# A change to a kernel

A Trainium2 kernel in raw Bass. Each change is traced through the code before it is run; then its result is given, and at the end why.

## The inputs

From the reference program:

~~~python
kernel_name = 'mk_seq_preln_d1_jaxref_r8_ed78f1'
_drawn_inputs = setup_inputs
def setup_inputs(seed: int=0):
    np.random.seed(seed)
    _w = jnp.asarray
    def _L0_attn_setup():
        import jax, jax.numpy as jnp
        import numpy as np
        N_HEAD = 16
        key = jax.random.key(seed)
        ks = jax.random.split(key, 5)
        B, T, C = (4, 128, 128)
        d = C // N_HEAD
        x = jax.random.normal(ks[0], (B, T, C), dtype=jnp.float32)
        w_attn = jax.random.normal(ks[1], (C, 3 * C), dtype=jnp.float32) * 0.02
        w_proj = jax.random.normal(ks[2], (C, C), dtype=jnp.float32) * 0.02
        embk = 0.02 * jax.random.normal(ks[3], (T, d), dtype=jnp.float32)
        embv = 0.02 * jax.random.normal(ks[4], (T, d), dtype=jnp.float32)
        return {'x': x, 'w_attn': w_attn, 'w_proj': w_proj, 'embk': embk, 'embv': embv}
    _L0_attn_in = _L0_attn_setup()
    def _L0_ffn_setup():
        import jax, jax.numpy as jnp
        import numpy as np
        DIM = 128
        INTER = 128
        N_EXPERTS = 8
        TOPK = 2
        N_SHARED = 2
        key = jax.random.key(seed)
        ks = jax.random.split(key, 10)
        s = 0.02
        return {'x': jax.random.normal(ks[0], (4, 256, DIM), dtype=jnp.float32), 'gate_w': jax.random.normal(ks[1], (N_EXPERTS, DIM), dtype=jnp.float32) * s, 'gate_bias': jax.random.normal(ks[2], (N_EXPERTS,), dtype=jnp.float32) * s, 'w1': jax.random.normal(ks[3], (N_EXPERTS, INTER, DIM), dtype=jnp.float32) * s, 'w3': jax.random.normal(ks[4], (N_EXPERTS, INTER, DIM), dtype=jnp.float32) * s, 'w2': jax.random.normal(ks[5], (N_EXPERTS, DIM, INTER), dtype=jnp.float32) * s, 'sw1': jax.random.normal(ks[6], (N_SHARED * INTER, DIM), dtype=jnp.float32) * s, 'sw3': jax.random.normal(ks[7], (N_SHARED * INTER, DIM), dtype=jnp.float32) * s, 'sw2': jax.random.normal(ks[8], (DIM, N_SHARED * INTER), dtype=jnp.float32) * s}
    _L0_ffn_in = _L0_ffn_setup()
    _d = {'L0_attn_x': _L0_attn_in['x'], 'L0_attn_w_attn': _L0_attn_in['w_attn'], 'L0_attn_w_proj': _L0_attn_in['w_proj'], 'L0_attn_embk': _L0_attn_in['embk'], 'L0_attn_embv': _L0_attn_in['embv'], 'L0_ffn_gate_w': _L0_ffn_in['gate_w'], 'L0_ffn_gate_bias': _L0_ffn_in['gate_bias'], 'L0_ffn_w1': _L0_ffn_in['w1'], 'L0_ffn_w3': _L0_ffn_in['w3'], 'L0_ffn_w2': _L0_ffn_in['w2'], 'L0_ffn_sw1': _L0_ffn_in['sw1'], 'L0_ffn_sw3': _L0_ffn_in['sw3'], 'L0_ffn_sw2': _L0_ffn_in['sw2']}
    _x0 = _d['L0_attn_x']
    _d['L0_attn_x'] = jax.random.normal(jax.random.fold_in(jax.random.key(seed), 1), (8, 512, 128), dtype=_x0.dtype)
    del _x0
    return _d
def setup_inputs(seed=0):
    import zlib
    import numpy as np
    out = dict(_drawn_inputs(seed))
    spreads = {}
    factors = {'L0_attn_w_attn': 8.0,
     'L0_attn_w_proj': 8.0,
     'L0_attn_embk': 8.0,
     'L0_attn_embv': 8.0,
     'L0_ffn_gate_w': 8.0,
     'L0_ffn_gate_bias': 8.0,
     'L0_ffn_w1': 8.0,
     'L0_ffn_w3': 8.0,
     'L0_ffn_w2': 8.0,
     'L0_ffn_sw1': 6.881,
     'L0_ffn_sw3': 6.836,
     'L0_ffn_sw2': 6.84}
    for name, (base, spread) in spreads.items():
        noise = np.random.default_rng([zlib.crc32(name.encode()), seed]).standard_normal(out[name].shape)
        drawn = base * np.exp(spread * noise) if base else spread * noise
        out[name] = jnp.asarray(drawn.astype(out[name].dtype))
    for name, factor in factors.items():
        out[name] = (out[name] * factor).astype(out[name].dtype)
    return out
~~~

## The kernel

This version passes the check below. Parts that the changes do not touch are left out, as marked.

~~~python
from contextlib import ExitStack
import numpy as np
import concourse.bass as bass
from concourse import mybir
F32 = mybir.dt.float32
BF16 = mybir.dt.bfloat16
ALU = mybir.AluOpType
ACT = mybir.ActivationFunctionType
AX = mybir.AxisListType
P = 128
B, T, C = 8, 512, 128
H, D = 16, 8
NI = T // P
NREL = 128
TILES = B * NI
SCALE = 1.0 / np.sqrt(np.float32(D))
EPS = 1e-5
BIG = 1e30
GB = 2
G = B // GB
NH = GB * H
QUADS = NH // 4
Q_PART = [0, 0, 1, 1, 2, 0]
K_PART = [0, 1, 0, 1, 0, 2]
NPART = len(Q_PART)
KR = D * NPART
VD = D + 1
E = 8
TOPK = 2
NSH = 2
CH = 512
GI = G * NI
NQ = GI * QUADS
NEAR = 5
RSLOTS = 5
WSLOTS = 8
PROBS = 5
MINS = 32
MISC = 3
HEADS_OF = [4, 2, 1, 1]
UNITS = [(q, w) for q in range(NQ) for w in range(4 // HEADS_OF[q // QUADS % NI])]
NU = len(UNITS)
FIRST = [UNITS.index((q, 0)) for q in range(NQ)] + [NU]
def row(q):
    return q // QUADS % NI
def last(q):
    return FIRST[q + 1] - 1
def heads_before(m):
    return sum(HEADS_OF[row(q)] for q, w in UNITS[:m])
HEADS_BEFORE = [heads_before(m) for m in range(NU + 1)]
def rel_slots():
    at = []
    for q in range(NQ):
        ahead = 5 if row(q) == 0 else 6
        at.append(max(0, FIRST[q] - ahead, *at[-1:]))
    return at
REL_SLOT = rel_slots()
RVN = 4
AV_LAG = 5
RV_TAIL = (7, 8, 9, 10)
def rv_slot(e, c):
    if e + 1 < GI:
        return last(QUADS * (e + 1) + (3 if row(QUADS * (e + 1)) == 0 else 1) + c) + AV_LAG
    return NU - 1 + RV_TAIL[c]
SLOTS = rv_slot(GI - 1, RVN - 1) + 14
def schedule():
    due = []
    for q in range(NQ):
        due.append((REL_SLOT[q], 1, ("rel", q)))
        due.append((last(q) + AV_LAG, 0, ("av", q)))
    for e in range(GI):
        for c in range(RVN):
            due.append((rv_slot(e, c), 2, ("rv", e, c)))
        for n, op in enumerate((("yt", e, 0), ("yt", e, 1), ("yb", e), ("pj", e))):
            due.append((rv_slot(e, RVN - 1) + (2, 3, 5, 7)[n], 3, op))
    due.sort(key=lambda d: d[:2])
    ops = [[] for m in range(SLOTS)]
    bank, before, holder = {}, {}, [None] * MISC
    free = [0] * MISC
    late = {}
    for m in range(SLOTS):
        for item in [d for d in due if d[0] <= m]:
            slot, rank, (kind, *what) = item
            line = "post" if rank == 3 else kind
            if late.get(line) == m or (kind == "rel" and m and any(op[0] == "rel" for op in ops[m])):
                continue
            use, hold = (kind, *what), 1 if kind in ("rel", "yb") else 2
            if kind == "av":
                use, hold = ("av", what[0] // 4), (last(what[0] + 3) + AV_LAG - m + 2 if what[0] % 4 == 0 else 0)
            if kind == "rv":
                use, hold = ("rv", what[0]), (rv_slot(what[0], RVN - 1) - m + 2 if what[1] == 0 else 0)
            if use not in bank:
                n = min(range(MISC), key=lambda k: (free[k], k))
                if free[n] > m and m:
                    late[line] = m
                    continue
                bank[use] = n
                if holder[n] is not None:
                    before[use] = holder[n]
                holder[n], free[n] = use, m + hold
            ops[m].append((kind, *what))
            due.remove(item)
    assert not due
    return ops, bank, before
OPS, BANK, BEFORE = schedule()
SLOT_OF = {op: m for m in range(SLOTS) for op in OPS[m]}
REL_AT = [SLOT_OF["rel", q] for q in range(NQ)]
READ_AT = [max(REL_AT[q] + 3, FIRST[max(q - NEAR + 1, 0)]) if REL_AT[q] else 0 for q in range(NQ)]
def on_act(m):
    q, w = UNITS[m]
    return row(q) > 0 and w % 2 == 1
COPIES = {flag: [0] + [sum(on_act(n) == flag for n in range(m + 1)) for m in range(NU)] for flag in (True, False)}
def wait(engine, signal, n):
    if n > 0:
        engine.wait_ge(signal, n)
def qkv_part(nc, t, x, w_attn, w_proj, e_k, e_k127, e_k127h, e_v, e_v127, part_of_row, qk_rows, v_dram, w_slots):
    with ExitStack() as ctx:
        sb = lambda name, shape, dt: ctx.enter_context(nc.sbuf_tensor(name, shape, dt))
        sem = lambda name: ctx.enter_context(nc.semaphore(name))
        ps = lambda name, shape: ctx.enter_context(nc.psum_tensor(name, shape, F32))
        GT = GB * NI
        w_sb = sb("w_attn_sb", [P, 3 * C], F32)
        xs = sb("xs", [P, TILES, C], F32)
        sq = sb("sq", [P, GT, C], F32)
        stat = sb("stat", [P, 5, TILES], F32)
        rstd = sb("rstd", [P, TILES], F32)
        xnT = sb("xnT", [P, 2, GT * P], F32)
        parts = sb("parts", [P, 2, 2, 3, GT * P], BF16)
        k32 = sb("k32", [P, 2, GT * P], F32)
        rest = sb("rest", [P, 2, 2, GT * P], F32)
        vg = sb("vg", [P, 2, GT, H, VD], F32)
        ek = sb("ek", [KR, NREL], F32)
        ekr = sb("ekr", [KR, 2, NREL], F32)
        ekp = sb("ekp", [KR, 3, NREL], BF16)
        k127 = sb("k127", [KR, 1], F32)
        k127h = sb("k127h", [P, 1], F32)
        nk127h = sb("nk127h", [P, 1], F32)
        eps = sb("eps", [P, 1], F32)
        v127 = sb("v127", [P, C], F32)
        rowsel = sb("rowsel", [KR, 3], F32)
        xT_ps = ps("xT_ps", [P, 2, 512])
        q_ps = ps("q_ps", [P, 2, 512])
        k_ps = ps("k_ps", [P, 2, 512])
        v_ps = ps("v_ps", [P, 2, 512])
        w_in = sem("w_in")
        vec_in = sem("vec_in")
        tab_in = sem("tab_in")
        wp_in = sem("wp_in")
        bias_done = sem("bias_done")
        id_done = sem("id_done")
        x_in = [sem(f"x_in{g}") for g in range(G)]
        sum_done = sem("sum_done")
        xc_done = sem("xc_done")
        sq_done = sem("sq_done")
        ssq_done = sem("ssq_done")
        sd_done = sem("sd_done")
        rstd_done = sem("rstd_done")
        xn_done = sem("xn_done")
        xT_ready = sem("xT_ready")
        xnT_done = sem("xnT_done")
        q_ready = sem("q_ready")
        k_ready = sem("k_ready")
        v_ready = sem("v_ready")
        p1_done = sem("p1_done")
        k32_done = sem("k32_done")
        rest_done = sem("rest_done")
        p2_done = sem("p2_done")
        p3_done = sem("p3_done")
        vg_done = sem("vg_done")
        out_done = [sem(f"out_done{n}") for n in range(2)]
        tab = sem("tab")
        ones_done = sem("ones_done")
        mask_done = sem("mask_done")
        mask_out = sem("mask_out")
        x_tiles = x.rearrange("b (i p) c -> p (b i) c", p=P)
        NOUT = 2 * NPART + 1
        block = ctx.enter_context(nc.Block())
        @block.sync
        def _(sp):
            def load_x(g):
                lot = slice(g * GT, (g + 1) * GT)
                sp.dma_start(xs[:, lot, :], x_tiles[:, lot, :]).then_inc(x_in[g], 16)
# ... lines 183 to 260 left out
            def stats(g):
                lot = slice(g * GT, (g + 1) * GT)
                act.wait_ge(xc_done, g + 1)
                wait(act, ssq_done, g)
                nc.scalar.activation(sq[:, :, :], xs[:, lot, :], ACT.Square).then_inc(sq_done, 1)
                act.wait_ge(ssq_done, g + 1)
                act.wait_ge(bias_done, 1)
                nc.scalar.activation(stat[:, 4, lot], stat[:, 2, lot], ACT.Sqrt, bias=eps[:, 0:1],
                                     scale=1.0 / C).then_inc(sd_done, 1)
            def copy_turned(g):
                h = g % 2
                wait(act, v_ready, g - 1)
                for n in range(2):
                    act.wait_ge(xT_ready, 2 * g + 1 + n)
                    nc.scalar.activation(xnT[:, h, n * 512:(n + 1) * 512], xT_ps[:, n, :], ACT.Copy).then_inc(xnT_done, 1)
# ... lines 276 to 298 left out
        def _(dve):
# ... lines 300 to 348 left out
                dve.wait_ge(tab, 6)
                nc.vector.tensor_tensor(ekp[:, 2, :], ekr[:, 1, :], ekp[:, 1, :], ALU.subtract).then_inc(tab, 1)
                dve.wait_ge(tab, 7)
                nc.vector.tensor_scalar(ekr[:, 0, :], ekp[:, 0, :], rowsel[:, 0:1], None, ALU.mult).then_inc(tab, 1)
                dve.wait_ge(tab, 8)
                nc.vector.scalar_tensor_tensor(out=ekr[:, 1, :], in0=ekp[:, 1, :], scalar=rowsel[:, 1:2],
                                               in1=ekr[:, 0, :], op0=ALU.mult, op1=ALU.add).then_inc(tab, 1)
                dve.wait_ge(tab, 9)
                nc.vector.scalar_tensor_tensor(out=t["te"][0:KR, :], in0=ekp[:, 2, :], scalar=rowsel[:, 2:3],
                                               in1=ekr[:, 1, :], op0=ALU.mult, op1=ALU.add).then_inc(tab, 1)
            nc.vector.memset(eps[:, :], EPS)
            dve.wait_ge(vec_in, 16 * 2)
            nc.vector.tensor_scalar(nk127h[:, :], k127h[:, :], -1.0, None, ALU.mult).then_inc(bias_done, 1)
            stats(0)
            for g in range(G):
                if g + 1 < G:
                    stats(g + 1)
                else:
                    tables()
                split(g)
def attention_part(nc, t, x, qk_rows, v_dram, w_slots, x1_dram):
    with ExitStack() as ctx:
        sb = lambda name, shape, dt: ctx.enter_context(nc.sbuf_tensor(name, shape, dt))
        ps = lambda name, shape: ctx.enter_context(nc.psum_tensor(name, shape, F32))
        sem = lambda name: ctx.enter_context(nc.semaphore(name))
        ident, te, tv, wp, qkb, near = t["ident"], t["te"], t["tv"], t["wp"], t["qkb"], t["near"]
        vb = sb("vb", [P, 2, GB * NI, H * VD], F32)
        xr = sb("xr", [P, 2, GB, C], F32)
        relS = sb("relS", [P, RSLOTS, 2, P, 2], F32)
        nmin = sb("nmin", [P, MINS], F32)
        prob = sb("prob", [P, PROBS, T], F32)
        pT = sb("pT", [P, 2, 4, T], F32)
        ptmp = sb("ptmp", [P, 4, P], F32)
        pcT = sb("pcT", [P, 2, P, NH], F32)
        y = sb("y", [P, 2, GB, T], F32)
        rvn = sb("rvn", [P, NH, D], F32)
        rden = sb("rden", [P, 2, 4, 4], F32)
        ysum = sb("ysum", [P, 2, H, D], F32)
        yn = sb("yn", [P, GB, C], F32)
        ynT = sb("ynT", [P, GB, P], F32)
        x1 = sb("x1", [P, 2, GB, C], F32)
        qk_ps = ps("qk_ps", [P, 3, 512])
        tp_ps = ps("tp_ps", [P, 2, 512])
        misc_ps = ps("misc_ps", [P, MISC, 512])
        qkb_in = [sem(f"qkb_in{n}") for n in range(QUADS)]
        v_in = [sem(f"v_in{n}") for n in range(2)]
        xr_in = [sem(f"xr_in{n}") for n in range(2)]
        x1_out = [sem(f"x1_out{n}") for n in range(2)]
        w_out = [sem(f"w_out{n}") for n in range(WSLOTS)]
        near_in = [sem(f"near_in{n}") for n in range(NEAR)]
        rel_ready = sem("rel_ready")
        rel_done = sem("rel_done")
        qk_ready = sem("qk_ready")
        min_done = sem("min_done")
        exp_done = sem("exp_done")
        tp_ready = sem("tp_ready")
        pTa_done = sem("pTa_done")
        pTv_done = sem("pTv_done")
        ptmp_done = sem("ptmp_done")
        pc_done = sem("pc_done")
        av_done = sem("av_done")
        av_copied = sem("av_copied")
        rv_ready = sem("rv_ready")
        rvn_done = sem("rvn_done")
        yt_ready = sem("yt_ready")
        rden_done = sem("rden_done")
        ysum_done = sem("ysum_done")
        yn_done = sem("yn_done")
        yb_ready = sem("yb_ready")
        ynT_done = sem("ynT_done")
        pj_ready = sem("pj_ready")
        x1_done = sem("x1_done")
        x_tiles = x.rearrange("b (i p) c -> p b i c", p=P)
        x1_tiles = x1_dram.rearrange("b (i p) c -> p b i c", p=P)
        def wait_copied(engine, m):
            wait(engine, pTa_done, COPIES[True][m + 1])
            wait(engine, pTv_done, COPIES[False][m + 1])
        READ = {
            "rel": lambda q: (rel_done, q + 1),
            "av": lambda n: (av_copied, n + 1),
            "rv": lambda e: (rvn_done, e + 1),
            "yt": lambda e, b: (ysum_done, GB * e + b + 1),
            "yb": lambda e: (ynT_done, e + 1),
            "pj": lambda e: (x1_done, e + 1),
        }
        def take(pe, *use):
            if use in BEFORE:
                kind, *what = BEFORE[use]
                pe.wait_ge(*READ[kind](*what))
            return misc_ps[:, BANK[use], :]
        def misc(*use):
            return misc_ps[:, BANK[use], :]
        with nc.Block() as block:
            @block.sync
            def _(sp):
                def load_qk(g, u):
                    if g:
                        sp.wait_ge(qk_ready, last(GI // G * QUADS * (g - 1) + QUADS * (NI - 1) + u) + 1)
                    b, h = divmod(4 * u, H)
                    src = qk_rows[:, :, h:h + 4, g * GB + b, :, :].rearrange("r d h k t -> (r d) h (k t)")
                    dst = qkb[0:KR, 4 * u:4 * u + 4, :, :].rearrange("p h k t -> p h (k t)")
                    sp.dma_start(dst, src).then_inc(qkb_in[u], 16)
                def load_v(g):
                    if g >= 2:
                        sp.wait_ge(av_done, NI * QUADS * (g - 1))
                    sp.dma_start(vb[:, g % 2, :, :], v_dram[:, g * GB * NI:(g + 1) * GB * NI, :]).then_inc(v_in[g % 2], 16)
                def put_rel(q):
                    k = q % WSLOTS
                    sp.wait_ge(rel_done, q + 1)
                    if q >= WSLOTS:
                        sp.wait_ge(near_in[(q - WSLOTS) % NEAR], 16 * ((q - WSLOTS) // NEAR + 1))
                    whole = w_slots[k]
                    pitch = 4 * P * 2
                    dst = bass.AP(whole.tensor, whole.offset + 2, [[pitch + 2, P], [2 * P * 2, 2], [1, 2 * P]])
                    sp.dma_start(dst, relS[:, q % RSLOTS, :, :, :].rearrange("p a j h -> p a (j h)")).then_inc(w_out[k], 16)
                def get_near(q):
                    k = q % WSLOTS
                    c = P if row(q) == 0 else 0
                    sp.wait_ge(w_out[k], 16 * (q // WSLOTS + 1))
                    if q >= NEAR:
                        sp.wait_ge(min_done, HEADS_BEFORE[FIRST[q - NEAR + 1]])
                    sp.dma_start(near[:, q % NEAR, :, 2 * P + c:4 * P, :].rearrange("p a c h -> p a (c h)"),
                                 w_slots[k][:, :, c:2 * P, :].rearrange("p a c h -> p a (c h)")
                                 ).then_inc(near_in[q % NEAR], 16)
                def load_residual(e):
                    g, i = divmod(e, NI)
                    wait(sp, x1_done, e - 1)
                    sp.dma_start(xr[:, e % 2, :, :], x_tiles[:, g * GB:(g + 1) * GB, i, :]).then_inc(xr_in[e % 2], 16)
                def store(e):
                    g, i = divmod(e, NI)
                    sp.wait_ge(x1_done, e + 1)
                    sp.dma_start(x1_tiles[:, g * GB:(g + 1) * GB, i, :], x1[:, e % 2, :, :]).then_inc(x1_out[e % 2], 16)
                for u in range(3):
                    load_qk(0, u)
                for m in range(SLOTS):
                    for q in range(NQ):
                        if READ_AT[q] == m > 0:
                            get_near(q)
                    for q in range(NQ):
                        if REL_AT[q] == m:
                            put_rel(q)
                        if REL_AT[q] == m == 0:
                            if q + 3 < QUADS:
                                load_qk(0, q + 3)
                            if q:
                                get_near(q - 1)
                    if m == 0:
                        get_near(REL_AT.count(0) - 1)
                        for u in range(REL_AT.count(0) + 2, QUADS):
                            load_qk(0, u)
                        load_v(0)
                    for q in range(NQ):
                        if m == last(q) + 1 and row(q) == NI - 1 and q // QUADS // NI + 1 < G:
                            load_qk(q // QUADS // NI + 1, q % QUADS)
                        if m == last(q) + 8 and q % (NI * QUADS) == 0 and q // QUADS // NI + 1 < G:
                            load_v(q // QUADS // NI + 1)
                    for e in range(GI):
                        if m == SLOT_OF["yt", e, 0]:
                            load_residual(e)
                        if m == SLOT_OF["pj", e] + 3:
                            store(e)
                assert SLOT_OF["pj", GI - 1] + 3 < SLOTS
                for n in range(2):
                    sp.wait_ge(x1_out[n], 16 * GI // 2)
            @block.gpsimd
            def _(pool):
                def near_probs(q):
                    e, u = divmod(q, QUADS)
                    i = row(q)
                    wait_copied(pool, last(q))
                    if u == 0 and e >= 2:
                        pool.wait_ge(rv_ready, RVN * (e - 1))
                    dst = pcT[:, e % 2, :, 4 * u:4 * u + 4].rearrange("p t h -> p h t")
                    if i == 0:
                        nc.gpsimd.tensor_copy(dst, pT[:, q % 2, :, 0:P]).then_inc(pc_done, 1)
                        return
                    near_q = q - QUADS * (e // NI + 1)
                    wait(pool, pc_done, q)
                    nc.gpsimd.affine_select(out=ptmp[:, :, :], in_=pT[:, q % 2, :, (i - 1) * P:i * P],
                                            compare_op=ALU.is_gt, fill=0.0, base=0, pattern=[[0, 4], [-1, P]],
                                            channel_multiplier=1).then_inc(ptmp_done, 1)
                    pool.wait_ge(ptmp_done, near_q + 1)
                    nc.gpsimd.tensor_tensor(dst, ptmp[:, :, :], pT[:, q % 2, :, i * P:(i + 1) * P],
                                            ALU.add).then_inc(pc_done, 1)
                for q in range(NQ):
                    near_probs(q)
            @block.tensor
            def _(pe):
                def rel(q):
                    e, u = divmod(q, QUADS)
                    i = row(q)
                    if i == 0:
                        pe.wait_ge(qkb_in[u], 16 * (e // NI + 1))
                    bank = take(pe, "rel", q)
                    for h in range(4):
                        ins = nc.tensor.matmul(bank[:, h * P:(h + 1) * P], qkb[:, 4 * u + h, 0, i * P:(i + 1) * P],
                                               te[:, :], start=True, stop=True)
                    ins.then_inc(rel_ready, 1)
                def qk(m):
                    q, w = UNITS[m]
                    i, u = row(q), q % QUADS
                    wide = (i + 1) * P
                    wait(pe, exp_done, m - 2)
                    for h in range(HEADS_OF[i]):
                        n = 4 * u + HEADS_OF[i] * w + h
                        ins = nc.tensor.matmul(qk_ps[:, m % 3, h * wide:(h + 1) * wide],
                                               qkb[:, n, 0, i * P:(i + 1) * P], qkb[:, n, 1, 0:wide],
                                               start=True, stop=True)
                    ins.then_inc(qk_ready, 1)
                def tp(m):
                    q, w = UNITS[m]
                    i = row(q)
                    if m >= 2:
                        wait_copied(pe, m - 2)
                    pe.wait_ge(exp_done, m + 1)
                    for n in range(HEADS_OF[i] * (i + 1)):
                        ins = nc.tensor.transpose(tp_ps[:, m % 2, n * P:(n + 1) * P],
                                                  prob[:, m % PROBS, n * P:(n + 1) * P], ident[:, :])
                    ins.then_inc(tp_ready, 1)
                def av(q):
                    e, u = divmod(q, QUADS)
                    g, i = divmod(e, NI)
                    b, a = divmod(u, 4)
                    if a == 0:
                        take(pe, "av", q // 4)
                    if i == 0 and u == 0:
                        pe.wait_ge(v_in[g % 2], 16 * (g // 2 + 1))
                    bank = misc("av", q // 4)
                    wait_copied(pe, last(q))
                    for j in range(i + 1):
                        for h in range(4):
                            n = 4 * a + h
                            ins = nc.tensor.matmul(bank[32 * h:32 * h + VD, a * P:(a + 1) * P],
                                                   vb[:, g % 2, b * NI + j, n * VD:(n + 1) * VD],
                                                   pT[:, q % 2, h, j * P:(j + 1) * P],
                                                   start=(a == 0 and j == 0), stop=(a == 3 and j == i),
                                                   skip_group_check=True)
                    ins.then_inc(av_done, 1)
                def rv(e, c):
                    if c == 0:
                        pe.wait_ge(pc_done, QUADS * (e + 1))
                        take(pe, "rv", e)
                    bank = misc("rv", e)
                    lot = 32 // RVN
                    for a in range(lot * c, lot * (c + 1)):
                        for tq in range(4):
                            tau = 32 * tq + a
                            ins = nc.tensor.matmul(bank[32 * tq:32 * tq + NH, a * D:(a + 1) * D], pcT[:, e % 2, tau, :],
                                                   tv[:, tau, :], start=True, stop=True)
                    ins.then_inc(rv_ready, 1)
                def yt(e, b):
                    pe.wait_ge(av_copied, GB * e + b + 1)
                    bank = take(pe, "yt", e, b)
                    for u in range(4):
                        ins = nc.tensor.transpose(bank[:, u * P:(u + 1) * P], y[:, e % 2, b, u * P:(u + 1) * P],
                                                  ident[:, :])
                    ins.then_inc(yt_ready, 1)
                def yb(e):
                    pe.wait_ge(yn_done, GB * (e + 1))
                    bank = take(pe, "yb", e)
                    for b in range(GB):
                        ins = nc.tensor.transpose(bank[:, b * P:(b + 1) * P], yn[:, b, :], ident[:, :])
                    ins.then_inc(yb_ready, 1)
                def pj(e):
                    pe.wait_ge(ynT_done, e + 1)
                    bank = take(pe, "pj", e)
                    for b in range(GB):
                        ins = nc.tensor.matmul(bank[:, b * C:(b + 1) * C], ynT[:, b, :], wp[:, :], start=True, stop=True)
                    ins.then_inc(pj_ready, 1)
                do = {"rel": rel, "av": av, "rv": rv, "yt": yt, "yb": yb, "pj": pj}
                for kind, *what in OPS[0]:
                    do[kind](*what)
                for m in range(SLOTS):
                    if m < NU:
                        qk(m)
                    if 0 <= m - 3 < NU:
                        tp(m - 3)
                    for kind, *what in OPS[m] if m else []:
                        do[kind](*what)
            @block.scalar
            def _(act):
                def rel_copy(q):
                    act.wait_ge(rel_ready, q + 1)
                    if q >= RSLOTS:
                        k = q - RSLOTS
                        act.wait_ge(w_out[k % WSLOTS], 16 * (k // WSLOTS + 1))
                    nc.scalar.activation(relS[:, q % RSLOTS, :, :, :].rearrange("p a j h -> p a h j"),
                                         misc("rel", q).rearrange("p (a h j) -> p a h j", a=2, h=2),
                                         ACT.Copy).then_inc(rel_done, 1)
                def pT_copy(m):
                    q, w = UNITS[m]
                    i = row(q)
                    n, wide = HEADS_OF[i], (i + 1) * P
                    act.wait_ge(tp_ready, m + 1)
                    wait(act, av_done, q - 1)
                    wait(act, pc_done, q - 1)
                    nc.scalar.activation(pT[:, q % 2, n * w:n * (w + 1), 0:wide],
                                         tp_ps[:, m % 2, 0:n * wide].rearrange("p (h s) -> p h s", h=n),
                                         ACT.Copy).then_inc(pTa_done, 1)
                def exp(m):
                    i = row(UNITS[m][0])
                    wide = (i + 1) * P
                    wait(act, tp_ready, m - PROBS + 1)
                    act.wait_ge(min_done, HEADS_BEFORE[m + 1])
                    for h in range(HEADS_OF[i]):
                        k = HEADS_BEFORE[m] + h
                        ins = nc.scalar.activation(prob[:, m % PROBS, h * wide:(h + 1) * wide],
                                                   qk_ps[:, m % 3, h * wide:(h + 1) * wide], ACT.Exp,
                                                   bias=nmin[:, k % MINS:k % MINS + 1], scale=-1.0)
                    ins.then_inc(exp_done, 1)
                def av_copy(n):
                    e, b = divmod(n, GB)
                    act.wait_ge(av_done, 4 * n + 4)
                    if e >= 2:
                        act.wait_ge(yt_ready, n - 2 * GB + 1)
                    nc.scalar.activation(y[:, e % 2, b, :], misc("av", n), ACT.Copy).then_inc(av_copied, 1)
                def turned_copy(e):
                    act.wait_ge(yb_ready, e + 1)
                    wait(act, pj_ready, e)
                    nc.scalar.activation(ynT[:, :, :], misc("yb", e)[:, 0:GB * P].rearrange("p (b t) -> p b t", b=GB),
                                         ACT.Copy).then_inc(ynT_done, 1)
                for kind, q in OPS[0]:
                    rel_copy(q)
                for m in range(SLOTS):
                    if 0 <= m - 4 < NU and on_act(m - 4):
                        pT_copy(m - 4)
                    if m < NU:
                        exp(m)
                    for kind, *what in OPS[m] if m else []:
                        if kind == "rel":
                            rel_copy(*what)
                        if kind == "av" and what[0] % 4 == 3:
                            av_copy(what[0] // 4)
                        if kind == "yb":
                            turned_copy(*what)
            @block.vector
            def _(dve):
                def pT_copy(m):
                    q, w = UNITS[m]
                    i = row(q)
                    n, wide = HEADS_OF[i], (i + 1) * P
                    dve.wait_ge(tp_ready, m + 1)
                    wait(dve, av_done, q - 1)
                    wait(dve, pc_done, q - 1)
                    nc.vector.tensor_copy(pT[:, q % 2, n * w:n * (w + 1), 0:wide],
                                          tp_ps[:, m % 2, 0:n * wide].rearrange("p (h s) -> p h s", h=n)
                                          ).then_inc(pTv_done, 1)
                def scores_min(m):
                    q, w = UNITS[m]
                    i = row(q)
                    wide = (i + 1) * P
                    dve.wait_ge(qk_ready, m + 1)
                    if w == 0:
                        dve.wait_ge(near_in[q % NEAR], 16 * (q // NEAR + 1))
                    for h in range(HEADS_OF[i]):
                        k = HEADS_BEFORE[m] + h
                        a, r = divmod(HEADS_OF[i] * w + h, 2)
                        scores = qk_ps[:, m % 3, h * wide:(h + 1) * wide]
                        nc.vector.tensor_tensor_reduce(out=scores, in0=scores, in1=near[:, q % NEAR, a, 4 * P - wide:4 * P, r],
                                                       scale=1.0, scalar=3e38, op0=ALU.add, op1=ALU.min,
                                                       accum_out=nmin[:, k % MINS:k % MINS + 1]).then_inc(min_done, 1)
                def near_values(e):
                    dve.wait_ge(rv_ready, RVN * (e + 1))
                    wait(dve, ysum_done, GB * e)
                    nc.vector.transpose(rvn[:, :, :].rearrange("p n d -> p d n"),
                                        misc("rv", e)[:, 0:32 * D].rearrange("p (t d) -> p d t", d=D)).then_inc(rvn_done, 1)
# ... lines 715 to 730 left out
                def residual(e):
                    dve.wait_ge(xr_in[e % 2], 16 * (e // 2 + 1))
                    dve.wait_ge(pj_ready, e + 1)
                    wait(dve, x1_out[e % 2], 16 * (e // 2))
                    nc.vector.tensor_tensor(x1[:, e % 2, :, :],
                                            misc("pj", e)[:, 0:GB * C].rearrange("p (b c) -> p b c", b=GB),
                                            xr[:, e % 2, :, :], ALU.add).then_inc(x1_done, 1)
                for m in range(SLOTS):
                    if 0 <= m - 4 < NU and not on_act(m - 4):
                        pT_copy(m - 4)
                    if m < NU:
                        scores_min(m)
                    for kind, *what in OPS[m - 1] if m else []:
                        if kind == "rv" and what[1] == RVN - 1:
                            near_values(what[0])
                        if kind == "yt":
# ... lines 747 to 749 left out
def expert_part(nc, t, x1_dram, gate_w, gate_bias, w1, w3, w2, out):
    NM = NSH + E
    with ExitStack() as ctx:
        sb = lambda name, shape, dt: ctx.enter_context(nc.sbuf_tensor(name, shape, dt))
        signals = []
        def sem(name):
            signals.append(ctx.enter_context(nc.semaphore(name)))
            return signals[-1]
        ps = lambda name, shape: ctx.enter_context(nc.psum_tensor(name, shape, F32))
        CT = CH // P
        NG = 4
        LT = TILES // NG
        TURNS = 2
        CHUNKS = TILES // CT // TURNS
        NY = E + 1
        AC = 1 + CT * E
# ... lines 766 to 794 left out
        w_in = ctx.enter_context(nc.semaphore("w2_in"))
        x1_in = [ctx.enter_context(nc.semaphore(f"x1_in{n}")) for n in range(NG)]
        order_done = ctx.enter_context(nc.semaphore("order_done"))
        sum_done = ctx.enter_context(nc.semaphore("sum2_done"))
        mean_done = ctx.enter_context(nc.semaphore("mean2_done"))
        xc_done = ctx.enter_context(nc.semaphore("xc2_done"))
        ssq_done = ctx.enter_context(nc.semaphore("ssq2_done"))
        var_done = ctx.enter_context(nc.semaphore("var2_done"))
        sd_done = ctx.enter_context(nc.semaphore("sd2_done"))
        rstd_done = ctx.enter_context(nc.semaphore("rstd2_done"))
# ... lines 805 to 819 left out
        out_done = [sem(f"out_done2{n}") for n in range(2)]
        cleared = range(min(q.num for q in signals), max(q.num for q in signals) + 1)
        def additions(k):
            return AC * (k // NY) + 1 + CT * (k % NY) if k >= 0 else 0
        def held(c):
            return (c - 1) % 2
        def scales(dve, at, j, buf):
            wait(dve, xn_done, j - 1)
            nc.vector.tensor_copy(rch[:, buf, :], rstd[:, bass.ds(at, CT)]).then_inc(rch_done, 1)
        def normalise(act, at, j, buf):
            act.wait_ge(rch_done, j + 1)
            wait(act, xT_ready, j - 1)
            for n in range(CT):
                ins = nc.scalar.activation(xn[:, buf, n:n + 1, :], xc[:, bass.ds(at + n, 1), :], ACT.Copy,
                                           scale=rch[:, buf, n:n + 1])
            ins.then_inc(xn_done, 1)
        def turn_tiles(pe, j, buf):
            pe.wait_ge(xn_done, j + 1)
            wait(pe, xnT_done, j)
            for n in range(CT):
                ins = nc.tensor.transpose(xT_ps[:, n * P:(n + 1) * P], xn[:, buf, n, :], t["ident"][:, :])
            ins.then_inc(xT_ready, 1)
        def copy_turned(act, j, buf):
            act.wait_ge(xT_ready, j + 1)
            nc.scalar.activation(xnT[:, buf, :], xT_ps[:, :], ACT.Copy).then_inc(xnT_done, 1)
        def gate_scores(pe, j, buf):
            pe.wait_ge(xnT_done, j + 1)
            wait(pe, sh_done, j)
            for n in range(CT):
                ins = nc.tensor.matmul(lg_ps[:, n * E:(n + 1) * E], xnT[:, buf, n * P:(n + 1) * P], gw[:, :],
                                       start=True, stop=True)
            ins.then_inc(lg_ready, 1)
        def exponentials(act, j):
            act.wait_ge(sh_done, j + 1)
            nc.scalar.activation(score[:, :, :], lg[:, :, :], ACT.Exp).then_inc(ex_done, 1)
        NCHAIN = 2 + 3 + 5 * TOPK + TOPK - 1 + 1
        wide = lambda r: red[:, r, :].unsqueeze(2).to_broadcast([P, CT, E])
        rows = lambda v: v[:, :].unsqueeze(1).to_broadcast([P, CT, E])
        def chained(dve, j, first):
            step = [NCHAIN * j + first]
            def then(ins):
                step[0] += 1
                ins.then_inc(chain, 1)
                dve.wait_ge(chain, step[0])
            return then
        def gates_shift(dve, j):
            then = chained(dve, j, 0)
            lgp = lg_ps[:, 0:CT * E].rearrange("p (n e) -> p n e", e=E)
            dve.wait_ge(lg_ready, j + 1)
            then(nc.vector.tensor_reduce(red[:, 0, :], lgp, AX.X, ALU.max))
            nc.vector.tensor_tensor(lg[:, :, :], lgp, wide(0), ALU.subtract).then_inc(sh_done, 1)
        def gates_softmax(dve, j):
            then = chained(dve, j, 1)
            dve.wait_ge(ex_done, j + 1)
            then(nc.vector.tensor_reduce(red[:, 1, :], score[:, :, :], AX.X, ALU.add))
            then(nc.vector.reciprocal(red[:, 2, :], red[:, 1, :]))
            then(nc.vector.tensor_tensor(score[:, :, :], score[:, :, :], wide(2), ALU.mult))
            then(nc.vector.tensor_tensor(biased[:, :, :], score[:, :, :], rows(gb), ALU.add))
        def gates_pick(dve, j, r):
            then = chained(dve, j, 5 + 6 * r)
            then(nc.vector.tensor_reduce(red[:, 3 + 2 * r, :], biased[:, :, :], AX.X, ALU.max))
            then(nc.vector.tensor_tensor(tmp[:, :, :], biased[:, :, :], wide(3 + 2 * r), ALU.is_equal))
            then(nc.vector.tensor_tensor(tmp[:, :, :], tmp[:, :, :], rows(order), ALU.mult))
            then(nc.vector.tensor_reduce(red[:, 4 + 2 * r, :], tmp[:, :, :], AX.X, ALU.max))
            then(nc.vector.tensor_tensor(pick[:, r, :, :], tmp[:, :, :], wide(4 + 2 * r), ALU.is_equal))
            if r + 1 < TOPK:
                then(nc.vector.scalar_tensor_tensor(out=biased[:, :, :], in0=pick[:, r, :, :], scalar=-BIG,
                                                    in1=biased[:, :, :], op0=ALU.mult, op1=ALU.add))
        def gates_write(dve, j, buf):
            then = chained(dve, j, NCHAIN - 1)
            then(nc.vector.tensor_tensor(tmp[:, :, :], pick[:, 0, :, :], pick[:, 1, :, :], ALU.add))
            wait(dve, acc_done, AC * j)
            nc.vector.tensor_tensor(gates[:, buf, :, :], score[:, :, :], tmp[:, :, :],
                                    ALU.mult).then_inc(gates_done, 1)
# ... lines 894 to 897 left out
            def _(sp):
                for n in range(NG):
                    lot = slice(n * LT, (n + 1) * LT)
                    sp.dma_start(x1s[:, lot, :], x1_tiles[:, lot, :]).then_inc(x1_in[n], 16)
                for dst, src in ((gw[:, :], gate_w), (gb[:, :], gate_bias), (w1_sb[:, :, :], w1), (w3_sb[:, :, :], w3),
                                 (w2_sb[:, :, :], w2)):
                    sp.dma_start(dst, src).then_inc(w_in, 16)
            @block.gpsimd
            def _(pool):
                for e in range(E):
                    ins = nc.gpsimd.memset(order[:, e:e + 1], float(E - e))
                ins.then_inc(order_done, 1)
            @block.tensor
            def _(pe):
                turn_tiles(pe, 0, held(0))
                pe.wait_ge(w_in, 16 * 5)
                gate_scores(pe, 0, held(0))
            @block.scalar
            def _(act):
                for n in range(TILES):
                    act.wait_ge(xc_done, n // LT + 1)
                    wait(act, ssq_done, n - 3)
                    nc.scalar.activation(sq[:, n % 4, :], xc[:, n, :], ACT.Square,
                                         accum_out=stat[:, 2, n:n + 1]).then_inc(ssq_done, 1)
                act.wait_ge(var_done, 1)
                nc.scalar.activation(stat[:, 4, :], stat[:, 3, :], ACT.Sqrt).then_inc(sd_done, 1)
                normalise(act, 0, 0, held(0))
                copy_turned(act, 0, held(0))
                exponentials(act, 0)
# ... lines 927 to 953 left out
        with nc.Fori(0, TURNS) as g:
            def following(c):
                return (g * CHUNKS + c + 1) * CT if c + 1 < CHUNKS else ((g + 1) % TURNS) * CHUNKS * CT
            with nc.Block() as block:
                @block.sync
                def _(sp):
                    for c in range(CHUNKS):
                        sp.wait_ge(acc_done, (c + 1) * AC)
                        sp.dma_start(out_tiles[:, bass.ds((g * CHUNKS + c) * CT, CT), :],
                                     acc[:, c % 2, :, :]).then_inc(out_done[c % 2], 16)
                    for c in range(2):
                        sp.wait_ge(out_done[c], 16 * CHUNKS // 2)
                @block.tensor
                def _(pe):
                    def hidden(c, m):
                        k = NM * c + m
                        rhs = xnT[:, held(c), :]
                        if m == 0:
                            wait(pe, xnT_done, c)
                        wait(pe, silu_done, k - 1)
                        wait(pe, hT_done, k - 1)
                        nc.tensor.matmul(h1_ps[:, k % 2, :], w1_sb[:, m, :], rhs, start=True,
                                         stop=True).then_inc(h1_ready, 1)
                        nc.tensor.matmul(h3_ps[:, k % 2, :], w3_sb[:, m, :], rhs, start=True,
                                         stop=True).then_inc(h3_ready, 1)
                    def product(c, u):
                        k = NY * c + u
                        ms = (0, 1) if u == 0 else (u + 1,)
                        pe.wait_ge(hT_done, NM * c + ms[-1] + 1)
                        wait(pe, acc_done, additions(k - 2))
                        for n in range(CT):
                            for m in ms:
                                ins = nc.tensor.matmul(y_ps[:, k % 2, n * P:(n + 1) * P],
                                                       hT[:, (NM * c + m) % 4, n * P:(n + 1) * P], w2_sb[:, m, :],
                                                       start=(m == ms[0]), stop=(m == ms[-1]))
                        ins.then_inc(y_ready, 1)
                    for c in range(CHUNKS):
                        for m in range(NM):
                            hidden(c, m)
                            if m == 0 and c:
                                product(c - 1, NY - 1)
                            if m >= 2:
# ... lines 996 to 1018 left out
                def _(dve):
                    def hidden(c, m):
                        k = NM * c + m
                        dve.wait_ge(silu_done, k + 1)
                        dve.wait_ge(h3_ready, k + 1)
                        if k >= 4:
                            cb, mb = divmod(k - 4, NM)
                            dve.wait_ge(y_ready, NY * cb + max(mb - 1, 0) + 1)
                        nc.vector.tensor_tensor(hT[:, k % 4, :], silu[:, k % 2, :], h3_ps[:, k % 2, :],
                                                ALU.mult).then_inc(hT_done, 1)
                    def add(c, u):
                        k = NY * c + u
                        dve.wait_ge(y_ready, k + 1)
                        if u == 0:
                            wait(dve, out_done[c % 2], 16 * (c // 2))
                            ys = y_ps[:, k % 2, :].rearrange("p (n c) -> p n c", c=C)
                            nc.vector.tensor_tensor(acc[:, c % 2, :, :], ys,
                                                    x1s[:, bass.ds((g * CHUNKS + c) * CT, CT), :],
                                                    ALU.add).then_inc(acc_done, 1)
                            return
                        wait(dve, gates_done, c)
                        for n in range(CT):
                            dve.wait_ge(acc_done, AC * c + 1 + (CT * (u - 2) + n + 1 if u > 1 else 0))
                            nc.vector.scalar_tensor_tensor(out=acc[:, c % 2, n, :],
                                                           in0=y_ps[:, k % 2, n * P:(n + 1) * P],
                                                           scalar=gates[:, held(c), n, u - 1:u], in1=acc[:, c % 2, n, :],
                                                           op0=ALU.mult, op1=ALU.add).then_inc(acc_done, 1)
                    for c in range(CHUNKS):
                        for m in range(NM):
                            if m == 0:
                                scales(dve, following(c), c, c % 2)
                            hidden(c, m)
                            if m == 0 and c:
                                add(c - 1, NY - 1)
                            if m >= 2:
# ... lines 1054 to 1064 left out
def block_kernel(nc, x, w_attn, w_proj, e_k, e_k127, e_k127h, e_v, e_v127, part_of_row, gate_w, gate_bias, w1, w3, w2,
                 out):
    qk_rows = nc.dram_tensor("qk_rows", [NPART, D, H, B, 2, T], BF16, kind="Internal").ap()
    w_slots = nc.dram_tensor("w_slots", [WSLOTS, P, 2, 2 * P, 2], F32, kind="Internal").ap()
    v_dram = nc.dram_tensor("v_dram", [P, TILES, H * VD], F32, kind="Internal").ap()
    x1_dram = nc.dram_tensor("x1_dram", [B, T, C], F32, kind="Internal").ap()
    with ExitStack() as ctx:
        sb = lambda name, shape, dt: ctx.enter_context(nc.sbuf_tensor(name, shape, dt))
# ... lines 1073 to 1081 left out
def kernel(**inputs):
# ... lines 1083 to 1090 left out
    arrays = {
# ... lines 1092 to 1094 left out
        "e_k": np.tile(ek[::-1].T, (len(K_PART), 1)),
        "e_k127": np.tile(ek[-1], len(K_PART))[:, None],
        "e_k127h": np.repeat(ek[-1], H)[:, None],
        "e_v": ev[turn],
        "e_v127": np.broadcast_to(np.tile(ev[-1], H), (P, C)),
# ... lines 1100 to 1108 left out
    for name, v in arrays.items():
        v = np.ascontiguousarray(v)
        feed[f"in_{name}"] = v
        args.append(nc.dram_tensor(f"in_{name}", v.shape, mybir.dt.from_np(v.dtype), kind="ExternalInput").ap())
    args.append(nc.dram_tensor("out_0", x.shape, F32, kind="ExternalOutput").ap())
    block_kernel(nc, *args)
    r = run_bass_kernel_spmd(nc, [feed], core_ids=[0])
    return r.results[0]["out_0"]
~~~

## The check

Each version is built for the chip and then run in the instruction-level simulator with its race detector on. The run must end, and the outputs must be finite and agree with the reference within bounds. A version can fail by a data race, a semaphore race, a deadlock, NaN or inf, wrong values, a read of memory that it has not written, or a refusal by the build. The simulator fills memory that was never written with NaN and refuses most reads of bytes that still belong to an earlier tile. The race detector takes semaphore waits and drains, with what follows from them, as order. Queue order serves between TensorE's matmuls and transposes, except in the row-tile case below; on another engine it does not order a compute instruction's write after an earlier compute instruction's read, whatever the distance. It also counts as data races, when nothing orders them, two engines on one PSUM bank and 32-partition quadrant, reads included; two matmuls from different row tiles of one tiling mode into one bank and quadrant; and two Pool instructions in which different Q7 cores both read or both write the same 16 partitions, the cores being counted from each operand's start partition. A wait on an engine's compute instruction covers its earlier compute instructions. Most reads of SBUF or PSUM bytes last written under another tensor's name are refused, padding included.

## Change 1, to the kernel above

~~~diff
--- before.py
+++ after.py
@@ -38,11 +38,11 @@
 MINS = 32
 MISC = 3
 HEADS_OF = [4, 2, 1, 1]
-UNITS = [(q, w) for q in range(NQ) for w in range(4 // HEADS_OF[q // QUADS % NI])]
+UNITS = [(q, w) for q in range(NQ) for w in range(4 // HEADS_OF[NI - 1 - q // QUADS % NI])]
 NU = len(UNITS)
 FIRST = [UNITS.index((q, 0)) for q in range(NQ)] + [NU]
 def row(q):
-    return q // QUADS % NI
+    return NI - 1 - q // QUADS % NI
 def last(q):
     return FIRST[q + 1] - 1
 def heads_before(m):
@@ -51,7 +51,7 @@
 def rel_slots():
     at = []
     for q in range(NQ):
-        ahead = 5 if row(q) == 0 else 6
+        ahead = 8 if row(q) <= 1 else 10
         at.append(max(0, FIRST[q] - ahead, *at[-1:]))
     return at
 REL_SLOT = rel_slots()
@@ -471,11 +471,11 @@
                                  w_slots[k][:, :, c:2 * P, :].rearrange("p a c h -> p a (c h)")
                                  ).then_inc(near_in[q % NEAR], 16)
                 def load_residual(e):
-                    g, i = divmod(e, NI)
+                    g, i = e // NI, row(QUADS * e)
                     wait(sp, x1_done, e - 1)
                     sp.dma_start(xr[:, e % 2, :, :], x_tiles[:, g * GB:(g + 1) * GB, i, :]).then_inc(xr_in[e % 2], 16)
                 def store(e):
-                    g, i = divmod(e, NI)
+                    g, i = e // NI, row(QUADS * e)
                     sp.wait_ge(x1_done, e + 1)
                     sp.dma_start(x1_tiles[:, g * GB:(g + 1) * GB, i, :], x1[:, e % 2, :, :]).then_inc(x1_out[e % 2], 16)
                 for u in range(3):
@@ -494,11 +494,11 @@
                                 get_near(q - 1)
                     if m == 0:
                         get_near(REL_AT.count(0) - 1)
-                        for u in range(REL_AT.count(0) + 2, QUADS):
+                        for u in range(REL_AT.count(0) + 3, QUADS):
                             load_qk(0, u)
                         load_v(0)
                     for q in range(NQ):
-                        if m == last(q) + 1 and row(q) == NI - 1 and q // QUADS // NI + 1 < G:
+                        if m == last(q) + 1 and row(q) == 0 and q // QUADS // NI + 1 < G:
                             load_qk(q // QUADS // NI + 1, q % QUADS)
                         if m == last(q) + 8 and q % (NI * QUADS) == 0 and q // QUADS // NI + 1 < G:
                             load_v(q // QUADS // NI + 1)
@@ -522,7 +522,7 @@
                     if i == 0:
                         nc.gpsimd.tensor_copy(dst, pT[:, q % 2, :, 0:P]).then_inc(pc_done, 1)
                         return
-                    near_q = q - QUADS * (e // NI + 1)
+                    near_q = q - QUADS * (e // NI)
                     wait(pool, pc_done, q)
                     nc.gpsimd.affine_select(out=ptmp[:, :, :], in_=pT[:, q % 2, :, (i - 1) * P:i * P],
                                             compare_op=ALU.is_gt, fill=0.0, base=0, pattern=[[0, 4], [-1, P]],
@@ -537,7 +537,7 @@
                 def rel(q):
                     e, u = divmod(q, QUADS)
                     i = row(q)
-                    if i == 0:
+                    if e % NI == 0:
                         pe.wait_ge(qkb_in[u], 16 * (e // NI + 1))
                     bank = take(pe, "rel", q)
                     for h in range(4):
@@ -567,11 +567,11 @@
                     ins.then_inc(tp_ready, 1)
                 def av(q):
                     e, u = divmod(q, QUADS)
-                    g, i = divmod(e, NI)
+                    g, i = e // NI, row(q)
                     b, a = divmod(u, 4)
                     if a == 0:
                         take(pe, "av", q // 4)
-                    if i == 0 and u == 0:
+                    if e % NI == 0 and u == 0:
                         pe.wait_ge(v_in[g % 2], 16 * (g // 2 + 1))
                     bank = misc("av", q // 4)
                     wait_copied(pe, last(q))
~~~

### Trace

**Step 1. The hunks.**
- `UNITS` and `row`: rows run 3,2,1,0 in each group of batches, so e=0 has row 3 with HEADS_OF 1 and 4 units per quad.
- `rel_slots`: lead becomes 8 (rows 0, 1) or 10 (rows 2, 3) slots; this touches `REL_SLOT`, `BANK`, `BEFORE`, `REL_AT`, `READ_AT`.
- `load_residual`, `store`: `i` becomes `row(QUADS * e)`; DRAM indices.
- `load_qk` first loads: range starts at count+3; the reload is keyed on row 0.
- `near_q`: subtracts `QUADS * (e // NI)`.
- `rel`: qkb wait on `e % NI == 0`.
- `av`: `i` from row; v wait on `e % NI == 0`.

**Step 2. Constants.** GB=2, G=4, NH=32, QUADS=8, GI=16, NQ=128. Units per quad: row 3: 4, row 2: 4, row 1: 2, row 0: 1. Per group 8*(4+4+2+1)=88, and NU=352. FIRST: q=0..7 at 0,4,..,28; q=8..15 at 32..60; q=16..23 at 64..78; q=24..31 at 80..87; q=32 at 88.

**Step 3. REL_SLOT.** q=0: max(0,-10)=0; q=1: 4-10 gives 0; q=2: 8-10 gives 0; q=3: 12-10=2; q=4: 6; q=5: 10. Three have REL_SLOT 0. In `schedule`, at m=0 the `and m` clauses allow several rel per slot. Banks: rel 0, 1, 2 take banks 0, 1, 2, hold 1. So `REL_AT.count(0)`=3 and OPS[0] holds only rels.

**Step 4. First qkb loads.** `load_qk(0, u)` for u=0,1,2 first. Then at m=0, q=0,1,2: `put_rel(q)`; `if q + 3 < QUADS: load_qk(0, q + 3)` gives u=3,4,5. Then `range(3 + 3, 8)` gives 6,7. Each of the eight is loaded once. The old +2 would have loaded u=5 twice, so the change is right. The near reads at m=0: `if q: get_near(q-1)` gives 0, 1, then `get_near(2)`. READ_AT is 0 for those with REL_AT 0, excluded by `m > 0`. Consistent.

**Step 5. rel order of bursts around row 0 to row 3.** q=24 (FIRST 80, row 0): 72; q=23 (row 1, FIRST 78): 70; q=31: 79; q=32 (row 3, FIRST 88): 78, lifted to max(78,79)=79. q=33: 92-10=82. One rel per slot: q=31 at 79, q=32 at 80 or later. q=16 (row 1, FIRST 64): 56; q=15 (row 2, FIRST 60): 50. Order stays monotone in q by the sort on slot and stable position; a rel refused for a bank marks `late`, so a later rel cannot overtake in that slot.

**Step 6. The reload against rel.** rel(32) waits `qkb_in[0] >= 32`, issued on PE near slot 80. That load is `load_qk(1, 0)`, which SP emits in slot m = last(q)+1 for row 0, u=0: q=24, last(24)=80, so m=81. `load_qk` waits `qk_ready >= last(8*3*1... )`: with g=1, index 4*8*0+24+0=24, so `qk_ready >= last(24)+1 = 81`. That is the qk of unit 80, which PE issues in slot 80 before the ops of slot 80: `qk(m)`, `tp(m-3)`, then OPS[m].
Question: does rel(32) come on PE before qk(80)? If rel(32) falls in slot 79, PE waits for qkb_in[0], which waits for qk_ready 81, which PE has not issued: a deadlock. If in slot 80 or later, qk(80) is already issued.
REL_SLOT[32]=79, and REL_SLOT[31] = FIRST[31]-8 = 87-8 = 79. Only one rel per slot, and rel 31 comes earlier in `due`, so rel 32 cannot be before 80. With the slot at 80: qk(80) needs `exp_done >= 78`, earlier units only. rel(33): REL_SLOT 82, needs qkb_in[1], waiting qk_ready >= last(25)+1=82, unit 81, issued. rel(34): 86 needs unit 82. No cycle through PE directly.

**Step 7. SP order for the reload.** SP in slot m first runs get_near with READ_AT==m, then put_rel with REL_AT==m, then load_qk. At slot 80, `put_rel(32)` waits `rel_done >= 33`. rel_done 33 needs rel(32) on PE, which waits for `load_qk(1,0)`. That load is issued by SP only at m=81, after `put_rel(32)` in slot 80 on the same in-order SP stream. If REL_AT[32]=80, SP waits on rel_done 33 and never issues load_qk: a deadlock. If REL_AT[32]=81, put_rel(32) still stands before load_qk in slot 81's body. Only REL_AT[32]>=82 is safe. So the exact slot matters.

**Step 8. REL_AT[32] exactly.** The bank pressure must be simulated near 70–82. MISC=3. The av holder: av group n=q//4 starts at last(4n)+5 and holds last(4n+3)-last(4n)+2 when on time. Row 1 group q=16..19: last 65,67,69,71: starts 70, free at 71+5+2=78. Group q=20..23: last(20)=73, starts 78, free at 79+7=86. Row 0 group 24..27: last 80, starts 85.
rv for e: `rv_slot(e,c)` = last(8(e+1)+(3 if row 0 else 1)+c)+5. e=1: last(17..20)+5 = 72,74,76,78; hold to 80. e=2 (next row 0): last(27..30)+5 = 88,89,90,91. Post ops of e=1: 80,81,83,85.
Hold lengths: yt 2, yb 1, pj 2, rel 1. 
Slot 70: av 16 takes a bank to 78, rel 23 another to 71. Slot 72: rel 24 takes one to 73, rv(1) another to 80. Slots 73–77: rel 25–29 reuse the one-slot bank. Slot 78: av 20 takes a bank to 86, and rel 30 the other to 79. Slot 79: rel 31, to 80; rel 32 is refused by the one-per-slot test. Slot 80: rel 32, due 79, sorts before yt(1,0), due 80; two banks have free = 80, so it is placed. REL_AT[32]=80.
A backlog before 70 is unlikely to change this: rels of row 1 come every second slot, av 12 holds a bank 56–70, and the posts of e=0 (58, 59, 61, 63) fit in the other two with no refusal.

**Step 9. Following it.** In slot 80 SP reaches `sp.wait_ge(rel_done, q + 1)` with 33. ScalarE's `rel_copy(32)` waits `rel_ready >= 33`. PE's `rel(32)` has e=4, `e % NI == 0`, and waits `qkb_in[0] >= 16 * 2`. Only one load of u=0 has been made, so the semaphore stands at 16. The second is in SP's slot 81 body, after the blocked wait. The `m == 0` loads give only g=0. The cycle is SP → ScalarE → PE → SP, and no other stream increments `qkb_in`. Before this change row 3 came last in the group: its reload of u=0 followed q=24's four units, with some 28 units to spare before the next group's first row; with row 0 last only eight units remain, and the lead of ten exceeds that.

**Step 10. Remaining places.** `near_q`: q=32 gives 24, and the first group has 24 near quads (rows 3, 2, 1), so the 25th increment is right. q=24..31 return before it. `av` with row 3: wait on `v_in` at e%4==0, u=0 precedes every use of the group, and j runs 0..3, all in the loaded group.
`load_residual` and `store` address row 3 for e=0 and write each (g,i) once. `pT_copy` in row 0: unit m in slot m+4 needs av(q-2), placed at m-2+5=m+3, ahead of it.
SP's early slots: `get_near(5)` needs FIRST[1]=4, with min_done HEADS_BEFORE[4]=4, from units 0–3; no cycle there. `near` columns below 2P are set in lines left out, but this hunk alters no width.

**Step 11. Weighing.** The addressing changes hold together. The wait cycle at rel 32 is certain on every schedule, since the order within SP and PE is fixed, and it occurs in the second group's first quad. No earlier unordered access was found in the first 80 slots. The forecast is a hang.

Verdict before the run: it deadlocks (chance of passing: 4 in 100).

### Result

The version deadlocked.

~~~text
DeadlockException: Deadlock detected!
simulate(): machine quiescent with 5 timeline(s) still parked — deadlock:
  Core 0: ACT waits for PE, PE waits for SP, SP waits for ACT.
  The program has branches, so an instruction said to be still to come may never run.
  Core 0: ACT is stuck at I-10396 (EventSemaphore, just before kernel.py:635): rel_ready (Sem161) is 32 and must be >= 33. PE I-3505 (Matmult, kernel.py:544) would add 1, but comes 4 instructions after I-3501, where PE is stuck; 95 more instructions would add to it.
  Core 0: PE is stuck at I-3501 (EventSemaphore, just before kernel.py:544): qkb_in0 (Sem134) is 16 and must be >= 32. SP I-676 (DMACopy, kernel.py:450) would add 16, but comes 5 instructions after I-669, where SP is stuck; 2 more instructions would add to it.
  Core 0: SP is stuck at I-669 (EventSemaphore, just before kernel.py:463): rel_done (Sem162) is 32 and must be >= 33. ACT I-10397 (Activation, kernel.py:635) would add 1, but comes 1 instruction after I-10396, where ACT is stuck; 95 more instructions would add to it.
  Core 0: PL is stuck at I-1502 (EventSemaphore, just before kernel.py:527): pTa_done (Sem167) is 38 and must be >= 39. ACT I-10401 (Activation, kernel.py:645) would add 1, but comes 3 instructions after I-10396, where ACT is stuck; 121 more instructions would add to it.
  Core 0: DVE is stuck at I-12630 (EventSemaphore, just before kernel.py:707): qk_ready (Sem163) is 81 and must be >= 82. PE I-3526 (Matmult, kernel.py:554) would add 1, but comes 22 instructions after I-3501, where PE is stuck; 270 more instructions would add to it.
~~~

## Trying a fix

Steps 7 to 9 found this cycle: SP waits for `rel_done` 33, ACT for `rel_ready` 33, PE for `qkb_in0` 32. Quad 33 repeats it in slot 82. Issuing each reload at `last(q)`, before `put_rel`, breaks both cycles and keeps the longer lead.

~~~diff
--- before.py
+++ after.py
@@ -486,4 +486,7 @@
                             get_near(q)
                     for q in range(NQ):
+                        if m == last(q) and row(q) == 0 and q // QUADS // NI + 1 < G:
+                            load_qk(q // QUADS // NI + 1, q % QUADS)
+                    for q in range(NQ):
                         if REL_AT[q] == m:
                             put_rel(q)
@@ -499,6 +502,4 @@
                         load_v(0)
                     for q in range(NQ):
-                        if m == last(q) + 1 and row(q) == 0 and q // QUADS // NI + 1 < G:
-                            load_qk(q // QUADS // NI + 1, q % QUADS)
                         if m == last(q) + 8 and q % (NI * QUADS) == 0 and q // QUADS // NI + 1 < G:
                             load_v(q // QUADS // NI + 1)
~~~

The reload of u=0 now waits on SP in slot 80 for `qk_ready` 81, which PE supplies with `qk(80)` before `rel(32)`; u=1 follows in slot 81, before quad 33 in slot 82. The wait that protects the old rows is unchanged. SP waits slightly earlier, but `qk(80)` needs only `exp_done` 78. The main risk is a later fault hidden by the hang, in the bank schedule or left-out lines. Chance of passing: 82 in 100.

The patched version passed the check.

The run confirms that moving the reload one slot earlier, ahead of `put_rel`, cures the deadlock; the cycle in slot 80 and its repeat in slot 82 both go with that move. It adds no wait and keeps the full lead. What it gives up is a little freedom on SP: `put_rel` now stands behind the reload's `qk_ready` wait. A later `rel` in `rel_slots` is another place. The patched version was not run on a chip.

## Why change 1 failed

SP is one in-order queue, so an input's reload must be issued before any SP wait that depends on a use of the reloaded input. The rule follows from the waits in the code. Before the change, 28 units and a lead of 5 kept `put_rel(32)` well behind the reload. A chip would hang too: the Trainium skill's page on debugging hangs names unsatisfiable semaphore waits as a cause.

The trace in hindsight. The forecast was right. Step 7 decided it, by setting SP's `put_rel` against the later `load_qk`. Step 8's hand schedule, `REL_AT[32]=80`, is borne out by `qk_ready` at 81, units 0 to 80 issued. That also settles its open doubt, "A backlog before 70 is unlikely to change this".

Step 9 has one miscount. "only eight units remain", set beside 28 counted after q=24, should be seven: units 81 to 87. The cycle does not depend on it.

Step 10 left the `near` columns to unprinted lines. The patched version keeps that code and passes.

To carry over. When tiles are reordered so that a producer runs earlier against a reload of its input, compare on each in-order queue the place of the reload, within its slot too, with the place of any wait that depends, through other engines, on that reload.
